# Index arithmetic in the semaphore waits of the adjacency packing and of the residual stage, and the layout of the Vector engine's per-tile packing block

A Trainium2 kernel in raw Bass, reviewed for correctness before it was run.

## The reference

~~~python
import numpy as np
import jax
import jax.numpy as jnp
def _softmax(x, axis=-1):
    return jax.nn.softmax(x, axis=axis)
def _gelu(x):
    return jax.nn.gelu(x, approximate=True)
def _silu(x):
    return jax.nn.silu(x)
def _sigmoid(x):
    return jax.nn.sigmoid(x)
def _layernorm(x, axis=-1, eps=1e-05):
    m = jnp.mean(x, axis=axis, keepdims=True)
    v = jnp.var(x, axis=axis, keepdims=True)
    return (x - m) / jnp.sqrt(v + eps)
def _scatter_add(tgt, idx, src, axis=0):
    return tgt.at[idx].add(src)
def _segment_sum(src, seg, n):
    return jax.ops.segment_sum(src, seg, n)
kernel_name = 'mk_adj_preln_d2_adj_r2_c1e627'
def setup_inputs(seed: int=0):
    np.random.seed(seed)
    _w = jnp.asarray
    def _rec_inputs():
        import jax
        import jax.numpy as jnp
        _gk = jax.random.key(seed)
        x = -0.000929 + 1 * jax.random.normal(jax.random.fold_in(_gk, 1), (8192, 128), jnp.float32)
        _w = (1.0 + jnp.arange(8192, dtype=jnp.float32)) ** (-0.5)
        _w = _w / _w.mean()
        _pij = jnp.clip(0.000244141 * _w[:, None] * _w[None, :], 0.0, 1.0)
        _a = jax.random.uniform(jax.random.fold_in(_gk, 2), (8192, 8192)) < _pij
        adj = _a.astype(jnp.int32)
        return (x, adj)
    x, adj = _rec_inputs()
    def _L0_gnn_setup():
        import jax, jax.numpy as jnp
        import numpy as np
        NEG_INF = -1000000000.0
        key = jax.random.key(seed)
        k1, k2, k3, k4 = jax.random.split(key, 4)
        N, Fin, Fout = (4096, 128, 128)
        h = jax.random.normal(k1, (N, Fin), dtype=jnp.float32)
        adj = jax.random.randint(k2, (N, N), 0, 2, dtype=jnp.int32)
        W = jax.random.normal(k3, (Fin, Fout), dtype=jnp.float32) * (1.0 / np.sqrt(Fin))
        a = jax.random.normal(k4, (2 * Fout,), dtype=jnp.float32) * (1.0 / np.sqrt(2 * Fout))
        return {'h': h, 'adj': adj, 'W': W, 'a': a}
    _L0_gnn_all = _L0_gnn_setup()
    _L0_gnn_in = {k: v for k, v in _L0_gnn_all.items() if k in ('W', 'a')}
    del _L0_gnn_all
    def _L1_gnn_setup():
        import jax, jax.numpy as jnp
        import numpy as np
        N = 4096
        D_IN = 128
        D_OUT = 128
        ALPHA = 0.2
        NEG = -9000000000000000.0
        key = jax.random.key(seed)
        k1, k2, k3, k4 = jax.random.split(key, 4)
        input = jax.random.normal(k1, (N, D_IN), dtype=jnp.float32)
        adj = jax.random.randint(k2, (N, N), 0, 2, dtype=jnp.int32)
        lim_w = 1.414 * np.sqrt(6.0 / (D_IN + D_OUT))
        W = jax.random.uniform(k3, (D_IN, D_OUT), jnp.float32, -lim_w, lim_w)
        lim_a = 1.414 * np.sqrt(6.0 / (2 * D_OUT + 1))
        a = jax.random.uniform(k4, (2 * D_OUT, 1), jnp.float32, -lim_a, lim_a)
        return {'input': input, 'adj': adj, 'W': W, 'a': a}
    _L1_gnn_all = _L1_gnn_setup()
    _L1_gnn_in = {k: v for k, v in _L1_gnn_all.items() if k in ('W', 'a')}
    del _L1_gnn_all
    return {'x': x, 'adj': adj, 'L0_gnn_W': _L0_gnn_in['W'], 'L0_gnn_a': _L0_gnn_in['a'], 'L1_gnn_W': _L1_gnn_in['W'], 'L1_gnn_a': _L1_gnn_in['a']}
def reference(x, adj, L0_gnn_W, L0_gnn_a, L1_gnn_W, L1_gnn_a):
    import jax
    import jax.numpy as jnp
    def _L0_gnn_ref(h, adj, W, a):
        import jax, jax.numpy as jnp
        import numpy as np
        NEG_INF = -1000000000.0
        Fout = W.shape[1]
        Wh = h @ W
        a1, a2 = (a[:Fout], a[Fout:])
        s_key = Wh @ a1
        s_qry = Wh @ a2
        e = jax.nn.leaky_relu(s_qry[:, None] + s_key[None, :], negative_slope=0.2)
        scores = jnp.where(adj > 0, e, jnp.float32(NEG_INF))
        attention = jax.nn.softmax(scores, axis=1)
        h_prime = attention @ Wh
        return jax.nn.elu(h_prime)
    def _L1_gnn_ref(input, adj, W, a):
        import jax, jax.numpy as jnp
        import numpy as np
        N = 4096
        D_IN = 128
        D_OUT = 128
        ALPHA = 0.2
        NEG = -9000000000000000.0
        h = input @ W
        a1 = a[:D_OUT, 0]
        a2 = a[D_OUT:, 0]
        e = (h @ a1)[:, None] + (h @ a2)[None, :]
        e = jnp.where(e > 0, e, ALPHA * e)
        e = jnp.where(adj > 0, e, NEG)
        attention = jax.nn.softmax(e, axis=1)
        h_prime = attention @ h
        return jax.nn.elu(h_prime)
    h = jnp.maximum(_layernorm(x, axis=-1), 0.0)
    x = x + _L0_gnn_ref(h, adj, L0_gnn_W, L0_gnn_a)
    h = jnp.maximum(_layernorm(x, axis=-1), 0.0)
    x = x + _L1_gnn_ref(h, adj, L1_gnn_W, L1_gnn_a)
    return x
_drawn_inputs = setup_inputs
def setup_inputs(seed=0):
    import zlib
    import numpy as np
    out = dict(_drawn_inputs(seed))
    spreads = {}
    factors = {}
    for name, (base, spread) in spreads.items():
        noise = np.random.default_rng([zlib.crc32(name.encode()), seed]).standard_normal(out[name].shape)
        drawn = base * np.exp(spread * noise) if base else spread * noise
        out[name] = jnp.asarray(drawn.astype(out[name].dtype))
    for name, factor in factors.items():
        out[name] = (out[name] * factor).astype(out[name].dtype)
    return out
~~~

## The kernel before

This version passed the check below.

Parts that the change does not touch are left out, as marked.

~~~python
from contextlib import ExitStack
import numpy as np
import concourse.bass as bass
from concourse import mybir
from concourse.alu_op_type import AluOpType as ALU
ACT = mybir.ActivationFunctionType
AX = mybir.AxisListType
F32 = mybir.dt.float32
BF16 = mybir.dt.bfloat16
I32 = mybir.dt.int32
U16 = mybir.dt.uint16
P = 128
WORD = 16
NW = P // WORD
FIND = 8
DEAL = 6
OPENING = ((1, 13), (2, 6), (3, 5), (2, 4), (4, 3), (4, 3))
Q, SLIM = 4, 2
CELLS = 16
RING = 4
CH = 4
EPS = 1e-5
ALPHA = 0.2
MASKED = -1e30
FLOOR = -1e28
BLOCK_CODE = 1 << WORD
CONSTANTS = 7
class Chain:
    def __init__(self, eng, sem):
        self.eng, self.sem, self.n = eng, sem, 0
    def done(self, ins):
        ins.then_inc(self.sem, 1)
        self.n += 1
    def wait(self):
        self.eng.wait_ge(self.sem, self.n)
    def link(self, ins):
        self.done(ins)
        self.wait()
    def restart(self):
        if self.n:
            self.wait()
            self.eng.sem_clear(self.sem)
            self.n = 0
def gat_two_layers(nc, x, adj, W0, a0, W1, a1, ident_c, code_c, bitmask_c, block_c, lane_c, iota_c, before_c, out):
    N, F = x.shape
    T = N // P
    T2 = T // 2
    NC2 = T // CH // 2
    LD = 4
    LW = N // LD
    BY_SCALAR = (1, 2)
    LB = LW // P
    VW = F + 3
    QC, KC, ONE = F, F + 1, F + 2
    VS = VW + 1
    opening = [o for k, o in enumerate(OPENING) if sum(n for n, _ in OPENING[:k + 1]) <= T]
    first_alike = sum(n for n, _ in opening)
    NO = len(opening)
    NP = NO + (T - first_alike) // Q
    SL = max(-(-T // g) * g for g in [SLIM, DEAL] + [g for _, g in opening])
    PW = NW + 1
    NG = -(-T // SLIM)
    table = nc.dram_tensor("value_table", [N, VS], F32, kind="Internal").ap()
    x1 = nc.dram_tensor("x_between_layers", [N, F], F32, kind="Internal").ap()
    layer_in, layer_out = [x, x1], [x1, out]
    with ExitStack() as ctx:
        def sb(name, shape, dt=F32):
            return ctx.enter_context(nc.sbuf_tensor(name, shape, dt))
        def sem(name):
            return ctx.enter_context(nc.semaphore(name))
        def sem2(name):
            return [sem(f"{name}{i}") for i in range(2)]
        ident = sb("ident", [P, P])
        ones = sb("ones", [P, P])
        code_f = sb("code_f", [P, NW])
        code = sb("code", [P, NW], BF16)
        bitmask = sb("bitmask", [P, P], U16)
        blockcode = sb("blockcode", [P, T])
        lane = sb("lane", [P, 1])
        iota = sb("iota", [P, P])
# ... lines 81 to 83 left out
        WT = sb("WT", [P, P])
# ... lines 85 to 93 left out
        adj_in = gathered[:, 0:LD * LW].bitcast(I32).rearrange("p (k n) -> p k n", k=LD)
        occ = sb("occ", [P, T])
        occ01 = sb("occ01", [P, T])
        base = sb("base", [P, T])
        cnt = sb("cnt", [P, 2])
        top = sb("top", [P, 2, NW, FIND])
# ... lines 100 to 113 left out
        nslots = sb("nslots", [1, T], I32)
        nset = sb("nset", [1, NP], I32)
        ngather = sb("ngather", [1, NG, NP], I32)
        load = sb("load", [1, T], I32)
        idxs = sb("idxs", [P, RING, CELLS], I32)
# ... lines 119 to 144 left out
        ps = ctx.enter_context(nc.psum_tensor("ps", [P, 8, 512], F32))
# ... lines 146 to 151 left out
        s_cen, s_var, s_std = sem2("s_cen"), sem2("s_var"), sem2("s_std")
        s_xin, s_h, s_hT, s_hTs = sem2("s_xin"), sem2("s_h"), sem2("s_hT"), sem2("s_hTs")
        s_wh, s_vrow, s_q, s_vs, s_tab = sem2("s_wh"), sem2("s_vrow"), sem2("s_q"), sem2("s_vs"), sem2("s_tab")
        s_sum, s_sumrep = sem("s_sum"), sem("s_sumrep")
        s_adj = [sem(f"s_adj{i}") for i in range(LD)]
        s_conv = [sem(f"s_conv{i}") for i in range(LD)]
        s_pack = [sem(f"s_pack{i}") for i in range(LD)]
        s_code, s_cntT, s_occ, s_cnt = sem2("s_code"), sem2("s_cntT"), sem("s_occ"), sem("s_cnt")
        s_relu, s_lane, s_items, s_dealt = sem("s_relu"), sem("s_lane"), sem("s_items"), sem("s_dealt")
        s_slots, s_packed, s_counted = sem("s_slots"), sem("s_packed"), sem("s_counted")
        s_idx, s_rows, s_zq = [[sem(f"{n}{r}") for r in range(RING)] for n in ("s_idx", "s_rows", "s_zq")]
        s_kr, s_kT, s_mb, s_mrep = [[sem(f"{n}{r}") for r in range(RING)] for n in ("s_kr", "s_kT", "s_mb", "s_mrep")]
        s_d, s_p, s_pv, s_fall, s_corr = [[sem(f"{n}{r}") for r in range(RING)] for n in ("s_d", "s_p", "s_pv", "s_fall", "s_corr")]
        s_qb, s_qrep, s_hmin, s_em, s_fin = sem("s_qb"), sem("s_qrep"), sem("s_hmin"), sem("s_em"), sem("s_fin")
        s_xres, s_out = sem2("s_xres"), sem2("s_out")
        s_held = sem("s_held")
        s_vchain, s_gchain = sem("s_vchain"), sem("s_gchain")
        class Tiles:
            def __init__(self, p):
                if isinstance(p, int) and p < NO:
                    self.first, (self.n, self.G) = sum(n for n, _ in opening[:p]), opening[p]
                else:
                    self.first, self.n, self.G = p * Q - (NO * Q - first_alike), Q, SLIM
            def cells(self, flat):
                return flat[:, 0:self.n * self.G * P].rearrange("p (t s i) -> p t s i", t=self.n, s=self.G)
        def each_set(eng, body):
            p = 0
            while p < NP:
                rounds = (NP - 2 - p) // RING if p > NO else 0
                if rounds < 1:
                    body(p, Tiles(p), p % RING, p % 2)
                    p += 1
                    continue
                with eng.Fori(0, rounds) as j:
                    for i in range(p, p + RING):
                        body(j * RING + i, Tiles(j * RING + i), i % RING, i % 2)
                p += rounds * RING
        def half(p):
            return p // 2
        def registers(eng, name, start):
            regs = [eng.alloc_register(f"{name}{r}") for r in range(RING)]
            for r in regs:
                eng.reg_mov(r, start)
            return regs
        def chunk(dram, c):
            return dram[bass.ds(c * (CH * P), CH * P), :].rearrange("(q p) f -> p q f", p=P)
        def credit(eng, *sems):
            for s in sems:
                eng.sem_inc(s, 1)
        def hold(eng, s, value):
            eng.wait_ge(s, value)
            eng.sem_inc(s_held, 1)
        block = ctx.enter_context(nc.Block())
        @block.sync
        def _(sp):
            for dst, src in ((ident, ident_c), (code_f, code_c), (bitmask, bitmask_c), (blockcode, block_c),
                             (lane, lane_c), (iota, iota_c), (lanes_before, before_c)):
                sp.dma_start(dst[:, :], src).then_inc(s_const, 16)
            for l, (W, a) in enumerate(((W0, a0), (W1, a1))):
                sp.dma_start(Wx[l][:, 0:F], W).then_inc(s_W, 16)
                with nc.allow_non_contiguous_dma(reason="256 numbers"):
                    sp.dma_start(acol[l][:, :], a.rearrange("(s p) -> p s", p=P)).then_inc(s_W, 16)
            def load_x(layer):
                with sp.Fori(0, NC2) as cc:
                    for b in range(2):
                        sp.wait_ge(s_cen[b], layer * NC2 + cc + 1)
                        sp.dma_start(xin[:, b], chunk(layer_in[layer], 2 * cc + b)).then_inc(s_xin[b], 16)
            def load_adj():
                with sp.Fori(0, T2) as tt:
                    for b in range(2):
                        t = 2 * tt + b
                        for k in range(LD):
                            sp.wait_ge(s_conv[k], t + 1)
                            sp.dma_start(adj_in[:, k], adj[bass.ds(t * P, P), k * LW:(k + 1) * LW]).then_inc(s_adj[k], 16)
            def rows_of(dram, S):
                return dram[bass.ds(S.first * P, S.n * P), :].rearrange("(t i) f -> i t f", t=S.n)
            def residual_and_store(layer):
                def store(p, b):
                    sp.wait_ge(s_fin, layer * NP + p + 3)
                    S = Tiles(p)
                    sp.dma_start(rows_of(layer_out[layer], S), obuf[:, b, 0:S.n]).then_inc(s_out[b], 16)
                def body(p, S, r, b):
                    sp.wait_ge(s_fin, layer * NP + p + 1)
                    sp.dma_start(xres[:, b, 0:S.n], rows_of(layer_in[layer], S)).then_inc(s_xres[b], 16)
                    if isinstance(p, int) and p == 0:
                        return
                    store(p - 1, 1 - b)
                each_set(sp, body)
                store(NP - 1, 1)
                for b in range(2):
                    sp.wait_ge(s_out[b], 16 * (NP // 2) * (layer + 1))
            load_x(0)
            load_adj()
# ... lines 245 to 248 left out
        def _(pool):
# ... lines 250 to 261 left out
            def gather(layer):
                for b in range(2):
                    pool.wait_ge(s_tab[b], 16 * NC2 * (layer + 1))
                def gather_group(S, r, g):
                    u = pool.snap(unit[r])
                    hold(pool, s_pv[r], u)
                    c = S.n * S.G
                    pool.tensor_copy(idxs[:, r, 0:c].rearrange("p (t s) -> p t s", t=S.n),
                                     idx[:, bass.ds(S.first, S.n), bass.ds(g * S.G, S.G)]).then_inc(s_idx[r], 1)
                    n = [pool.value_load(nslots[0:1, bass.ds(S.first + i, 1)], min_val=1, max_val=T) for i in range(S.n)]
                    hold(pool, s_idx[r], u)
                    for i in range(S.n):
                        for s in range(S.G):
# ... lines 275 to 298 left out
        def _(act):
            unit = registers(act, "act_unit", 1)
            landed = registers(act, "act_landed", 0)
            def project(layer):
# ... lines 303 to 313 left out
                def values(cc, b):
# ... lines 315 to 318 left out
                    else:
                        with act.If(c > 0):
                            hold(act, s_tab[b], 16 * c)
                    act.wait_ge(s_wh[b], c + 1)
                    act.wait_ge(s_vs[b], c + 1)
# ... lines 324 to 342 left out
            def attend(layer):
# ... lines 344 to 373 left out
                def first_score(p, S, r, b):
                    act.wait_ge(s_qrep, layer * NP + p + 1)
                    score(p, S, r, b, 0)
                    if not (isinstance(p, int) and p == NP - 1):
                        spread_query(Tiles(p + 1), 1 - b)
                def elu_exponential(p, S, b):
                    act.wait_ge(s_hmin, layer * NP + p + 1)
                    act.activation(hmin[:, b, 0:S.n], hmin[:, b, 0:S.n], ACT.Exp).then_inc(s_em, 1)
                def body(p, S, r, b):
                    if isinstance(p, int) and p == 0:
                        spread_query(S, 0)
                        first_score(p, S, r, b)
                        return
                    r1, b1, S1 = (r - 1) % RING, 1 - b, Tiles(p - 1)
                    if T <= S1.G:
                        first_score(p, S, r, b)
                        exponentials(S1, r1, b1)
                        elu_exponential(p - 1, S1, b1)
                        return
                    n = act.value_load(nset[0:1, bass.ds(p - 1, 1)], min_val=1, max_val=T)
                    with act.If(n > S1.G):
# ... lines 395 to 401 left out
                each_set(act, body)
                r, b, S = (NP - 1) % RING, (NP - 1) % 2, Tiles(NP - 1)
                exponentials(S, r, b)
                if T > S.G:
                    n = act.value_load(nset[0:1, NP - 1:NP], min_val=1, max_val=T)
                    with act.If(n > S.G):
                        later_groups(NP - 1, S, r, b, n)
                elu_exponential(NP - 1, S, b)
            def pack():
                def count(t, b):
                    act.wait_ge(s_occ, t + 1)
                    act.activation(occ01[:, :], occ[:, :], ACT.Sign, accum_out=cnt[:, b:b + 1]).then_inc(s_cnt, 1)
                def convert(t):
                    for i, k in enumerate(BY_SCALAR):
# ... lines 416 to 436 left out
        def _(dve):
            chain = Chain(dve, s_vchain)
            unit = registers(dve, "dve_unit", 1)
            def init():
                dve.memset(ones[:, :], 1.0).then_inc(s_memset, 1)
                chain.done(dve.memset(vrow[:, :, :, VW - 1:VS], 1.0))
                chain.done(dve.memset(acc[:, :, :, :], 0.0))
                dve.wait_ge(s_const, 16 * CONSTANTS)
                chain.link(dve.tensor_copy(code[:, :], code_f[:, :]))
# ... lines 446 to 454 left out
            def layernorm(layer):
                def centre(cc, b):
# ... lines 457 to 461 left out
                    chain.link(dve.tensor_reduce(total, xb, AX.X, ALU.add))
                    chain.link(dve.tensor_scalar(mean, total, 1.0 / F, None, ALU.mult))
                    dve.tensor_tensor(cb, xb, stat[:, b, 0, :, None].to_broadcast([P, CH, F]), ALU.subtract).then_inc(s_cen[b], 1)
                def scale(cc, b):
# ... lines 466 to 468 left out
                    dve.scalar_tensor_tensor(hrow[:, b], cen[:, b], 0.0, stat[:, b, 3, :, None].to_broadcast([P, CH, F]),
                                             ALU.max, ALU.mult).then_inc(s_h[b], 1)
                centre(0, 0)
                chain.restart()
# ... lines 473 to 487 left out
            def places(b):
                chain.link(dve.tensor_scalar(unused[:, :], iota[:, 0:FIND], cnt[:, b:b + 1], float(T * P), ALU.is_ge, ALU.mult))
                chain.link(dve.scalar_tensor_tensor(place[:, :], iota[:, 0:FIND], rank[:, 0:1], unused[:, :], ALU.add, ALU.add))
                chain.done(dve.tensor_scalar(to_lane[:, :], place[:, :], P - 1, None, ALU.bitwise_and))
                chain.done(dve.tensor_scalar(to_slot[:, :], place[:, :], P.bit_length() - 1, None, ALU.logical_shift_right))
                chain.wait()
                dve.tensor_tensor(at_lane[:, :, :], to_lane[:, :, None].to_broadcast([P, FIND, P]),
                                  iota[:, None, :].to_broadcast([P, FIND, P]), ALU.is_equal).then_inc(s_lane, 1)
            def largest(b):
                for w in range(NW):
                    chain.done(dve.max(top[:, b, w, :], codes[:, b, w, :]))
            def decode(b):
                chain.link(dve.tensor_copy(topi[:, :, :], top[:, b]))
                parts = topi[:, :, :].bitcast(U16).rearrange("p w (s h) -> p s w h", h=2)
                chain.done(dve.tensor_copy(item[:, :, 0:NW], parts[:, :, :, 0]))
                chain.done(dve.tensor_scalar(item[:, :, NW], parts[:, :, 0, 1], float(P), lane[:, 0:1], ALU.mult, ALU.add))
            def send_items():
                chain.link(dve.tensor_tensor(at_slot[:, :, :], to_slot[:, :, None].to_broadcast([P, FIND, DEAL]),
                                             iota[:, None, 0:DEAL].to_broadcast([P, FIND, DEAL]), ALU.is_equal))
                dve.tensor_tensor(items[:, :, :, :], item[:, :, None, :].to_broadcast([P, FIND, DEAL, PW]),
                                  at_slot[:, :, :, None].to_broadcast([P, FIND, DEAL, PW]), ALU.mult).then_inc(s_items, 1)
            def take_dealt():
                dve.wait_ge(s_dealt, dve.snap(deal))
                dve.reg_add(deal, deal, 1)
            def dealt_at(e):
                return dealt[:, bass.ds(e * DEAL, DEAL), :]
            dealt_ps = ps[:, 4, 0:DEAL * PW].rearrange("p (s w) -> p s w", s=DEAL)
            def keep_dealt(t, e):
                chain.done(dve.tensor_scalar(words[:, bass.ds(t, 1), bass.ds(e * DEAL, DEAL), :].rearrange("p t s w -> p (t s) w"),
                                             dealt_at(e)[:, :, 0:NW], -1.0, float(2 ** WORD - 1), ALU.mult, ALU.add))
                chain.done(dve.tensor_copy(idx[:, bass.ds(t, 1), bass.ds(e * DEAL, DEAL)].rearrange("p t s -> p (t s)"),
                                           dealt_at(e)[:, :, NW]))
            def next_deal():
                chain.link(dve.tensor_scalar(to_slot[:, :], to_slot[:, :], -float(DEAL), None, ALU.add))
            def further_deals(t, b):
                n = dve.value_load(load[0:1, bass.ds(t, 1)], min_val=0, max_val=2 * T)
                chain.restart()
                with dve.If(n > FIND):
# ... lines 526 to 528 left out
                        with dve.Fori(1, deals) as e:
                            next_deal()
                            send_items()
                            take_dealt()
                            chain.link(dve.tensor_copy(dealt_at(e), dealt_ps))
                            chain.restart()
                    if T > FIND:
                        with dve.If(rounds > 1):
                            with dve.Fori(1, rounds):
                                for w in range(NW):
                                    chain.done(dve.match_replace(codes[:, b, w, :], top[:, b, w, :], codes[:, b, w, :], 0.0))
                                more = cnt[:, b:b + 1]
                                chain.done(dve.tensor_scalar(more, more, -float(FIND), None, ALU.add))
                                chain.done(dve.tensor_scalar(rank[:, :], rank[:, :], float(FIND), None, ALU.add))
                                chain.wait()
                                places(b)
                                largest(b)
                                chain.wait()
                                decode(b)
                                chain.restart()
                                with dve.Fori(0, deals) as e:
                                    send_items()
                                    take_dealt()
                                    chain.done(dve.tensor_tensor(dealt_at(e), dealt_at(e), dealt_ps, ALU.add))
                                    next_deal()
                                    chain.restart()
                    with dve.If(deals > 1):
                        with dve.Fori(1, deals) as e:
                            keep_dealt(t, e)
                            chain.restart()
            def pack():
                def convert(t, k):
                    dve.wait_ge(s_adj[k], 16 * (t + 1))
                    dve.wait_ge(s_pack[k], t + 1)
                    dve.tensor_scalar(a01[:, k, :], adj_in[:, k, :], 0.0, None, ALU.is_gt).then_inc(s_conv[k], 1)
                def count_slots(t, b):
                    pc = ps[:, 2 + b, :]
                    dve.wait_ge(s_cntT[b], half(t) + 1)
                    with nc.allow_low_precision(reason="small whole numbers"):
                        chain.done(dve.tensor_reduce(nfind[0:1, bass.ds(t, 1)], pc[0:1, 0:P], AX.X, ALU.max))
                    chain.done(dve.tensor_scalar(total[:, 0:1], pc[0:1, P + 1:P + 2], float(P - 1), None, ALU.add))
                    chain.done(dve.tensor_copy(rank[:, :], pc[:, P:P + 1]))
                    chain.wait()
                    chain.link(dve.tensor_scalar(total[:, 1:2], total[:, 0:1], P.bit_length() - 1, None, ALU.logical_shift_right))
                    chain.link(dve.tensor_scalar(nslots[0:1, bass.ds(t, 1)], total[:, 1:2], 1.0, None, ALU.max))
                    chain.done(dve.scalar_tensor_tensor(load[0:1, bass.ds(t, 1)], total[:, 1:2], float(FIND - DEAL), nfind[0:1, bass.ds(t, 1)],
                                                        ALU.add, ALU.max))
                def keep_slots(t, b):
                    take_dealt()
                    chain.link(dve.tensor_copy(dealt_at(0), dealt_ps))
                    if T > min(FIND, DEAL):
                        further_deals(t, b)
                    keep_dealt(t, 0)
                def body(t, b, before, after):
                    pk = ps[:, 1 - b, 0:T * NW]
                    if after:
                        convert(t, 0)
                    if before:
                        for k in range(LD):
                            dve.wait_ge(s_pack[k], t + 1)
                        if not isinstance(t, int) or t > 1:
                            dve.wait_ge(s_cnt, t - 1)
                        dve.tensor_reduce(occ[:, :], pk.rearrange("p (c w) -> p c w", w=NW), AX.X, ALU.max).then_inc(s_occ, 1)
                        dve.wait_ge(s_occ, t)
                    if before:
                        chain.done(dve.scalar_tensor_tensor(base[:, :], occ[:, :], 0.0, blockcode[:, :], ALU.is_gt, ALU.mult))
                        chain.wait()
                        dve.tensor_tensor(codes[:, 1 - b], pk.rearrange("p (c w) -> p w c", w=NW),
                                          base[:, None, :].to_broadcast([P, NW, T]), ALU.add).then_inc(s_code[1 - b], 1)
                    if before:
                        hold(dve, s_code[1 - b], half(t - 1) + 2)
                        largest(1 - b)
                        if not (isinstance(t, int) and t == 1):
                            keep_slots(t - 2, b)
                        count_slots(t - 1, 1 - b)
                        places(1 - b)
                        decode(1 - b)
                        chain.wait()
                        send_items()
                    if after:
                        convert(t, 3)
                    chain.restart()
                body(0, 0, False, True)
                body(1, 1, True, True)
                with dve.Fori(0, T2 - 1) as j:
                    for i in (2, 3):
                        body(2 * j + i, i % 2, True, True)
                body(T, 0, True, False)
                keep_slots(T - 1, 1)
                opened = [Tiles(p) for p in range(NO)]
                runs = [(S.first, S.first + S.n, p, S.n, S.G) for p, S in enumerate(opened)]
                if NP > NO:
                    runs.append((first_alike, T, NO, Q, SLIM))
                for t0, t1, p0, n, G in runs:
                    chain.done(dve.tensor_reduce(nset[:, p0:p0 + (t1 - t0) // n],
                                                 nslots[:, t0:t1].rearrange("o (p i) -> o p i", i=n), AX.X, ALU.max))
                chain.link(dve.memset(rows[:, 0], 0.0))
                dve.sem_inc(s_packed, 1)
                for t0, t1, p0, n, G in runs:
                    groups, sets = -(-T // G), (t1 - t0) // n
                    clip = scratch[0:1, 0:groups * (t1 - t0)].rearrange("o (g t) -> o g t", g=groups)
                    chain.link(dve.scalar_tensor_tensor(clip, iota[0:1, 0:groups, None].to_broadcast([1, groups, t1 - t0]), -float(G),
                                                        nslots[:, None, t0:t1].to_broadcast([1, groups, t1 - t0]), ALU.mult, ALU.add))
                    chain.link(dve.tensor_scalar(clip, clip, 0.0, float(G), ALU.max, ALU.min))
                    count = gsum[:, 0:groups * sets].rearrange("o (g p) -> o g p", g=groups)
                    chain.link(dve.tensor_reduce(count, clip.rearrange("o g (p i) -> o g p i", i=n), AX.X, ALU.add))
                    chain.link(dve.tensor_scalar(ngather[:, 0:groups, p0:p0 + sets], count, 16.0, None, ALU.mult))
                dve.sem_inc(s_counted, 1)
                for r in range(1, RING):
# ... lines 638 to 640 left out
            def attend(layer):
                def mask_and_max(p, S, r, b, g):
# ... lines 643 to 650 left out
                    x = sc[:, b, 0:c * P]
                    chain.link(dve.scalar_tensor_tensor(x, bits[:, 0:c * P], MASKED, x, ALU.mult, ALU.add))
                    chain.link(dve.scalar_tensor_tensor(x, x, ALPHA, x, ALU.mult, ALU.max))
                    dve.tensor_reduce(kr[:, b, 0:S.n], S.cells(sc[:, b]).rearrange("p t s i -> p t i s"), AX.X, ALU.max).then_inc(s_kr[r], 1)
                def row_max(S, r, b, first):
# ... lines 656 to 664 left out
                        dve.tensor_tensor(m_fall[:, b, 0:S.n], run, new, ALU.subtract).then_inc(s_fall[r], 1)
                        dve.wait_ge(s_fall[r], u)
                        chain.link(dve.tensor_copy(run, new))
                    dve.tensor_copy(mb[:, b, 0:S.n], run[:, :, None].to_broadcast([P, S.n, P])).then_inc(s_mb[r], 1)
                def less_max(S, r, b, later=False):
                    u = dve.snap(unit[r])
                    if later:
                        dve.wait_ge(s_corr[r], u)
                    dve.wait_ge(s_fall[r], u)
                    dve.wait_ge(s_mrep[r], u)
                    x = S.cells(sc[:, b])
                    dve.tensor_tensor(x, x, mrep[b][:, 0:S.n, None, :].to_broadcast([P, S.n, S.G, P]), ALU.subtract).then_inc(s_d[r], 1)
                    dve.reg_add(unit[r], unit[r], 1)
                def accumulate(S, r, b):
                    dve.wait_ge(s_pv[r], dve.snap(unit[r]))
                    for i in range(S.n):
                        chain.done(dve.scalar_tensor_tensor(acc[:, b, i, :], acc[:, b, i, :], corr[:, b, i:i + 1],
                                                            prod[b][:, i, :], ALU.mult, ALU.add))
                    chain.wait()
                def normalise(S, r, b):
                    accumulate(S, r, b)
                    total, miss, over, x = acc[:, b, 0:S.n, ONE], empty[:, b, 0:S.n], den[:, b, 0:S.n], num[:, b, 0:S.n]
                    chain.link(dve.tensor_scalar(miss, total, 0.0, None, ALU.is_equal))
                    chain.done(dve.scalar_tensor_tensor(over, miss, float(N), total, ALU.mult, ALU.add))
                    for i in range(S.n):
                        chain.done(dve.scalar_tensor_tensor(x[:, i, :], sumrep[:, 0:F], empty[:, b, i:i + 1],
                                                            acc[:, b, i, 0:F], ALU.mult, ALU.add))
                    chain.wait()
                    chain.link(dve.reciprocal(over, over))
                    for i in range(S.n):
                        chain.done(dve.tensor_scalar(x[:, i, :], x[:, i, :], den[:, b, i:i + 1], None, ALU.mult))
                    chain.wait()
                    dve.tensor_scalar(hmin[:, b, 0:S.n], x, 0.0, None, ALU.min).then_inc(s_hmin, 1)
                def add_residual(p, S, b):
                    x = num[:, b, 0:S.n]
                    dve.wait_ge(s_em, layer * NP + p + 1)
                    chain.link(dve.scalar_tensor_tensor(x, x, 0.0, hmin[:, b, 0:S.n], ALU.max, ALU.add))
                    dve.wait_ge(s_xres[b], 16 * (layer * (NP // 2) + half(p) + 1))
                    if layer or not isinstance(p, int) or p > 1:
                        dve.wait_ge(s_out[b], 16 * (layer * (NP // 2) + half(p)))
                    dve.scalar_tensor_tensor(obuf[:, b, 0:S.n], x, -1.0, xres[:, b, 0:S.n], ALU.add, ALU.add).then_inc(s_fin, 1)
                def body(p, S, r, b):
                    r1, b1, later = (r - 1) % RING, 1 - b, not (isinstance(p, int) and p == 0)
                    S1 = Tiles(p - 1) if later else None
                    mask_and_max(p, S, r, b, 0)
                    if later:
                        normalise(S1, r1, b1)
                    row_max(S, r, b, True)
                    if later:
                        add_residual(p - 1, S1, b1)
                    less_max(S, r, b)
                    n = dve.value_load(nset[0:1, bass.ds(p, 1)], min_val=1, max_val=T)
                    chain.restart()
                    if T > S.G:
                        with dve.If(n > S.G):
                            with dve.Fori(1, (n + S.G - 1) // S.G) as g:
                                accumulate(S, r, b)
                                mask_and_max(p, S, r, b, g)
                                row_max(S, r, b, False)
                                less_max(S, r, b, True)
                                chain.restart()
                each_set(dve, body)
                S = Tiles(NP - 1)
                normalise(S, (NP - 1) % RING, (NP - 1) % 2)
                add_residual(NP - 1, S, (NP - 1) % 2)
                chain.restart()
            credit(dve, *s_h, *s_cen, *s_conv, *s_code, s_fin, s_fin)
            init()
            layernorm(0)
            value_sums(0)
            dve.wait_ge(s_slots, 2)
            pack()
            attend(0)
            layernorm(1)
            value_sums(1)
            attend(1)
        @block.tensor
        def _(pe):
# ... lines 743 to 754 left out
                pe.wait_ge(s_was, 4)
            def project(layer):
                def transposes(cc, b):
                    c = layer * NC2 + cc
                    pe.wait_ge(s_h[b], c + 2)
                    pe.wait_ge(s_hTs[b], c + 1)
                    for q in range(CH):
                        ins = pe.transpose(ps[:, b, q * P:(q + 1) * P], hrow[:, b, q, :], ident[:, :])
                    ins.then_inc(s_hT[b], 1)
                def products(cc, b):
                    c = layer * NC2 + cc
                    pe.wait_ge(s_hTs[b], c + 2)
                    pe.wait_ge(s_vrow[b], c + 1)
                    for q in range(CH):
                        ins = pe.matmul(ps[:, 2 + 2 * b + q // 2, (q % 2) * 256:(q % 2) * 256 + F + 2],
                                        hT[:, b, q * P:(q + 1) * P], Wx[layer][:, :], start=True, stop=True)
                    ins.then_inc(s_wh[b], 1)
                transposes(0, 0)
                with pe.Fori(0, NC2 - 1) as cc:
                    transposes(cc, 1)
                    products(cc, 0)
                    transposes(cc + 1, 0)
                    products(cc, 1)
                transposes(NC2 - 1, 1)
                products(NC2 - 1, 0)
                products(NC2 - 1, 1)
                for b in range(2):
                    pe.wait_ge(s_vs[b], NC2 * (layer + 1) + 1)
                for q in range(CH):
                    ins = pe.matmul(ps[:, 7, 0:VW], ones[:, :], vsum[:, q, 0:VW], start=(q == 0), stop=(q == CH - 1))
                ins.then_inc(s_sum, 1)
                pe.wait_ge(s_sumrep, layer + 1)
            def pack():
                def words_of(t, b):
                    third = not isinstance(t, int) or t > 1
                    if third:
                        deal_out()
                    pe.wait_ge(s_code[b], half(t) + 1)
                    for k in range(LD):
                        pe.wait_ge(s_conv[k], t + 2)
                        for c in range(LB):
                            at = (k * LB + c) * NW
                            ins = pe.matmul(ps[:, b, at:at + NW], a01[:, k, c * P:(c + 1) * P], code[:, :],
                                            start=True, stop=True)
                        ins.then_inc(s_pack[k], 1)
                        if k == 0 and (third or t == 1):
                            counts_of(t - 1, 1 - b)
                        if k == 0 and third:
                            further_deals(t - 2)
                def counts_of(t, b):
                    pe.wait_ge(s_cnt, t + 1)
                    n = cnt[:, b:b + 1]
                    pe.transpose(ps[0:1, 2 + b, 0:P], n, ident[:, :])
                    pe.matmul(ps[:, 2 + b, P:P + 1], lanes_before[:, :], n, start=True, stop=True)
                    pe.matmul(ps[0:1, 2 + b, P + 1:P + 2], n, ones[:, 0:1], start=True, stop=True).then_inc(s_cntT[b], 1)
                def deal_out():
                    d, u = pe.snap(deal), pe.snap(turn)
                    pe.wait_ge(s_items, d)
                    pe.wait_ge(s_lane, u)
                    for s in range(FIND):
                        ins = pe.matmul(ps[:, 4, 0:DEAL * PW], at_lane[:, s, :], items[:, s].rearrange("p d w -> p (d w)"),
                                        start=(s == 0), stop=(s == FIND - 1))
                    ins.then_inc(s_dealt, 1)
                    pe.reg_add(deal, deal, 1)
                def further_deals(t):
                    if T <= min(FIND, DEAL):
                        pe.reg_add(turn, turn, 1)
                        return
                    n = pe.value_load(load[0:1, bass.ds(t, 1)], min_val=0, max_val=2 * T)
                    with pe.If(n > FIND):
                        rounds = (pe.value_load(nfind[0:1, bass.ds(t, 1)], min_val=0, max_val=T) + FIND - 1) // FIND
                        deals = (pe.value_load(nslots[0:1, bass.ds(t, 1)], min_val=1, max_val=T) + DEAL - 1) // DEAL
                        with pe.If(deals > 1):
                            with pe.Fori(1, deals):
                                deal_out()
# ... lines 830 to 848 left out
            def attend(layer):
                def group(S, r, b, first_of=None):
                    u = pe.snap(unit[r])
                    if first_of is not None and not (isinstance(first_of, int) and first_of == NP - 1):
                        spread_query(first_of + 1, 1 - b)
                    pe.wait_ge(s_kr[r], u)
# ... lines 855 to 869 left out
                def spread_query(p, b):
                    pe.wait_ge(s_qb, layer * NP + p + 1)
                    for i in range(Tiles(p).n):
                        ins = pe.matmul(qrep[b][:, i, :], qb[:, b, i, :], ident[:, :], start=True, stop=True)
# ... lines 874 to 891 left out
def kernel(x, adj, L0_gnn_W, L0_gnn_a, L1_gnn_W, L1_gnn_a):
# ... lines 893 to 895 left out
    T = x.shape[0] // P
# ... lines 897 to 911 left out
    args = [nc.dram_tensor(k, a.shape, mybir.dt.from_np(a.dtype), kind="ExternalInput").ap() for k, a in arrays.items()]
    out = nc.dram_tensor("out_x", x.shape, F32, kind="ExternalOutput").ap()
    gat_two_layers(nc, *args, out)
    return run_bass_kernel_spmd(nc, [arrays], core_ids=[0]).results[0]["out_x"]
~~~

## The change

The change tidies the two-layer graph-attention kernel. The helper `half(p)`, which only returned `p // 2`, goes away, and each wait that used it spells out the division. In the packing body of the Vector engine, three consecutive `if before:` blocks become one, and a `chain.done(...)` followed by `chain.wait()` becomes `chain.link(...)`. The instruction stream of every engine is meant to stay as it was.

~~~diff
--- before.py
+++ after.py
@@ -185,10 +185,8 @@
                 with eng.Fori(0, rounds) as j:
                     for i in range(p, p + RING):
                         body(j * RING + i, Tiles(j * RING + i), i % RING, i % 2)
                 p += rounds * RING
-        def half(p):
-            return p // 2
         def registers(eng, name, start):
             regs = [eng.alloc_register(f"{name}{r}") for r in range(RING)]
             for r in regs:
                 eng.reg_mov(r, start)
@@ -562,9 +560,9 @@
                     dve.wait_ge(s_pack[k], t + 1)
                     dve.tensor_scalar(a01[:, k, :], adj_in[:, k, :], 0.0, None, ALU.is_gt).then_inc(s_conv[k], 1)
                 def count_slots(t, b):
                     pc = ps[:, 2 + b, :]
-                    dve.wait_ge(s_cntT[b], half(t) + 1)
+                    dve.wait_ge(s_cntT[b], t // 2 + 1)
                     with nc.allow_low_precision(reason="small whole numbers"):
                         chain.done(dve.tensor_reduce(nfind[0:1, bass.ds(t, 1)], pc[0:1, 0:P], AX.X, ALU.max))
                     chain.done(dve.tensor_scalar(total[:, 0:1], pc[0:1, P + 1:P + 2], float(P - 1), None, ALU.add))
                     chain.done(dve.tensor_copy(rank[:, :], pc[:, P:P + 1]))
@@ -589,15 +587,12 @@
                         if not isinstance(t, int) or t > 1:
                             dve.wait_ge(s_cnt, t - 1)
                         dve.tensor_reduce(occ[:, :], pk.rearrange("p (c w) -> p c w", w=NW), AX.X, ALU.max).then_inc(s_occ, 1)
                         dve.wait_ge(s_occ, t)
-                    if before:
-                        chain.done(dve.scalar_tensor_tensor(base[:, :], occ[:, :], 0.0, blockcode[:, :], ALU.is_gt, ALU.mult))
-                        chain.wait()
+                        chain.link(dve.scalar_tensor_tensor(base[:, :], occ[:, :], 0.0, blockcode[:, :], ALU.is_gt, ALU.mult))
                         dve.tensor_tensor(codes[:, 1 - b], pk.rearrange("p (c w) -> p w c", w=NW),
                                           base[:, None, :].to_broadcast([P, NW, T]), ALU.add).then_inc(s_code[1 - b], 1)
-                    if before:
-                        hold(dve, s_code[1 - b], half(t - 1) + 2)
+                        hold(dve, s_code[1 - b], (t - 1) // 2 + 2)
                         largest(1 - b)
                         if not (isinstance(t, int) and t == 1):
                             keep_slots(t - 2, b)
                         count_slots(t - 1, 1 - b)
@@ -698,11 +693,11 @@
                 def add_residual(p, S, b):
                     x = num[:, b, 0:S.n]
                     dve.wait_ge(s_em, layer * NP + p + 1)
                     chain.link(dve.scalar_tensor_tensor(x, x, 0.0, hmin[:, b, 0:S.n], ALU.max, ALU.add))
-                    dve.wait_ge(s_xres[b], 16 * (layer * (NP // 2) + half(p) + 1))
+                    dve.wait_ge(s_xres[b], 16 * (layer * (NP // 2) + p // 2 + 1))
                     if layer or not isinstance(p, int) or p > 1:
-                        dve.wait_ge(s_out[b], 16 * (layer * (NP // 2) + half(p)))
+                        dve.wait_ge(s_out[b], 16 * (layer * (NP // 2) + p // 2))
                     dve.scalar_tensor_tensor(obuf[:, b, 0:S.n], x, -1.0, xres[:, b, 0:S.n], ALU.add, ALU.add).then_inc(s_fin, 1)
                 def body(p, S, r, b):
                     r1, b1, later = (r - 1) % RING, 1 - b, not (isinstance(p, int) and p == 0)
                     S1 = Tiles(p - 1) if later else None
@@ -788,9 +783,9 @@
                 def words_of(t, b):
                     third = not isinstance(t, int) or t > 1
                     if third:
                         deal_out()
-                    pe.wait_ge(s_code[b], half(t) + 1)
+                    pe.wait_ge(s_code[b], t // 2 + 1)
                     for k in range(LD):
                         pe.wait_ge(s_conv[k], t + 2)
                         for c in range(LB):
                             at = (k * LB + c) * NW
~~~

## The check

The check is the build for the chip, then a run in the instruction-level simulator with its race detector on. The run must end, and the outputs must be finite and agree with the reference within bounds. The ways it can end:

A. it passes
B. a data race: two accesses to the same memory (SBUF, PSUM or DRAM) that nothing orders, a PSUM bank conflict among them
C. a semaphore race: a wait that different increments can meet, or an increment or clear that is not ordered with a wait and can change what the wait sees
D. deadlock or hang: instructions wait on each other for ever, whether the build finds the cycle, the simulator stops, or the run times out
E. NaN or inf turns up in an output or on the way
F. wrong values: finite, but they differ from the reference by more than the check allows
G. a read of memory that was never written or still holds another tile's data, or an access out of bounds
H. the build refuses the kernel: no space, an operand or instruction that the hardware rules do not allow, or a check of the builder such as low-precision accumulation
I. the chip stops the program with an error

## The review, before the run

The version before passed, so the question is whether any engine's instruction stream or any wait value differs.

**Division and precedence.** `half(p)` was `return p // 2`. In `t // 2 + 1`, `(t - 1) // 2 + 2` and `layer * (NP // 2) + p // 2 + 1`, the `//` binds tighter than `+`. The one compound argument, `t - 1`, keeps its parentheses. Loop values such as `2 * j + i` received the same `//` inside the helper, so the register expressions are the same.

**s_code.** T is 64. `credit` gives each parity 1, and each tile adds 1 to its own parity.
- At t = 1 the hold on `s_code[0]` wants 0 // 2 + 2 = 2, which is the credit plus tile 0.
- At t = 2 the hold on `s_code[1]` wants 1 // 2 + 2 = 2.
- At t = 64 it wants 63 // 2 + 2 = 33, which is 32 odd tiles plus the credit.
- TensorE's `pe.wait_ge(s_code[b], t // 2 + 1)` passes on the credit for t = 0 and 1. At t = 2 it needs 2, so bank `b` is rewritten only after the `codes` read of tile 0.

**s_cntT.** `counts_of` increments `s_cntT[b]` once per tile of that parity. `t // 2 + 1` is therefore exactly this tile's count, from 1 up to 32.

**s_xres and s_out.** The opening covers 16 tiles in 6 sets, so NP = 6 + 48 / 4 = 18 and NP // 2 = 9.
- Set p of layer l needs 16 · (9l + p // 2 + 1) on `s_xres[b]`. That is every load of its parity up to its own.
- `s_out[b]` needs 16 · (9l + p // 2), which is every earlier store from that half of `obuf`.
- SP issues the store of p − 2 in its body for p − 1, before the load for p, so no cycle forms.
- `add_residual` receives `p - 1` as its own parameter `p`, so the inlined `p // 2` names the right set.

**Merged blocks.** Nothing stood between the three `if before:` blocks, and `before` is a Python bool that nothing reassigns. The order remains: `s_pack` waits, `s_cnt` wait, `tensor_reduce` into `occ`, `dve.wait_ge(s_occ, t)`, `base`, `codes`, hold, `largest`. The `if after:` blocks at the two ends did not move.

**Same-engine hazards.** The Trainium skill's VectorE page says program order alone does not make a read after a write safe there.
- `occ` into `base` is still covered by `dve.wait_ge(s_occ, t)`.
- `base` into `codes` is covered by `chain.link`, whose body is `self.done(ins)` then `self.wait()`, exactly the pair it replaces. The chain's count `n` advances by 1 in both versions, so later waits and `restart()` see the same numbers.
- `codes` into `largest` is covered by the hold.
- Overwriting `occ` while ScalarE reads it is still prevented by `dve.wait_ge(s_cnt, t - 1)`.

**PSUM.** `pk` is read from bank `1 - b` after all four `s_pack[k]` waits, while TensorE fills bank `b`. Neither the addresses nor the flags changed.

**Shapes, dtypes, numerics, initialisation.** No operand, constant or allocation changed.

**Least trusted place.** The removal of `half` itself deserves the least trust. A call surviving in an unprinted line would raise a NameError during the build. The printed source has five calls: `count_slots`, the packing body, two in `add_residual`, and `words_of`. All five are replaced. The other waits counted by parity that are printed use `cc`, `c`, `NC2` or `NP // 2`, and the ring waits use `unit[r]`, so another caller is unlikely.

Chances: A 97%, B 0.4%, C 0.4%, D 0.4%, E 0.1%, F 0.3%, G 0.1%, H 1.2%, I 0.1%.

Forecast: A.

## The result

The version passed the check.

## Why

The version passed, and the printed lines explain why: the change alters how the code is written, but no wait value, instruction or instruction order that is printed.

**The inlined division.** The helper was `return p // 2`. Each of its five printed calls becomes the same `//` on the same argument. `//` binds tighter than `+`, and the one compound argument keeps its parentheses: `hold(dve, s_code[1 - b], (t - 1) // 2 + 2)`.

The input has 8192 rows, so T is 64. `credit` puts 1 on each parity of `s_code`.
- In `body(1, 1, True, True)` the hold wants 2 on `s_code[0]`: the credit plus tile 0.
- In `body(T, 0, True, False)` it wants 33 on `s_code[1]`: the credit plus 32 odd tiles.

Had the parentheses been lost, `t - 1 // 2 + 2` would be t + 2, which is 3 in `body(1, 1, True, True)`. The Vector engine would wait there first. The increment it lacks belongs to tile 2, which the same engine issues two bodies later, at t = 3. That would be a deadlock (not run).

Had the `+ 2` become `+ 1`, the credit alone would meet the first hold of each parity. `largest(1 - b)` could then read `codes` before the write was complete (not run).

**TensorE's wait.** `pe.wait_ge(s_code[b], t // 2 + 1)` passes on the credit for t = 0 and 1. At t = 2 it needs tile 0's increment. This orders the Vector engine's read of bank `b` before TensorE fills the bank again.

**The merged blocks.** `before` is a Python bool that nothing reassigns, and no statement stood between the three `if before:` blocks. `body(0, 0, False, True)` still skips them all.

Had the `codes` instruction slipped out of the block, tile 0's body would add a stray increment to `s_code[1]`. Every later wait on that parity would then be one too weak. At t = 3, TensorE's wait on `s_code[1]` would be met without tile 1's increment (not run).

**`chain.link`.** Its body is `self.done(ins)` and then `self.wait()`, which is the pair it replaces. `base` is therefore still complete before `codes` reads it, and `n` still advances by 1. With `chain.done` alone, no wait would order that read after the write (not run). The `occ` to `base` step keeps `dve.wait_ge(s_occ, t)`.

**The residual stage.** NP is 6 + 48 / 4 = 18, so each layer has 9 sets per parity. `16 * (layer * (NP // 2) + p // 2)` asks for all earlier stores of that parity and no more.

Had plain `p` stood in the `s_out` wait, set 2 of layer 0 would ask for 32 on `s_out[0]`, where only set 0's 16 can have arrived. The wait comes first in the Vector engine's code. Set 2's store on SP needs the `s_fin` increment that follows that wait, so the two would wait on each other (not run).

**What the evidence does not settle.** The left-out lines cannot be read. The pass shows that no call of the removed name was reached while the kernel was built. Equality with the previous instruction stream is argued from the text; no comparison of the built programs is shown.

## On a chip

Nothing shown is a run on a chip. By the code, the change sends the chip the same instructions and wait values as the earlier version, so it should add no risk of its own; whether the earlier version runs clean there is open. The Trainium skill's PSUM page says that two engines touching one bank and quadrant at once raise an error and mostly corrupt data, so the unchanged bank hand-offs through `s_pack` and `s_code` are among the things a chip run would still have to confirm.

## The review in hindsight

The forecast was right. The deciding step was to treat the change as a question of equal instruction streams and close it piece by piece: operator precedence, the one compound argument, the body of `chain.link`, and the absence of any statement between the merged blocks. It then checked the counts with numbers at both ends of the tile loop.

It also looked for the failure most natural to deleting a helper, a surviving call. It counted five printed calls against five replacements and kept a small chance for the build to fail. Its closing inference, "so another caller is unlikely", was a likelihood and was stated as one; the printed lines alone could not settle it.

There is no real flaw.

## What to carry to other kernels

When a helper is inlined into semaphore waits, check precedence and parentheses at each site, then work out the first and last wait values against the credits and increments. Count the calls of the removed name against the replacements. When conditional blocks are merged or a signal and its wait are folded into one call, confirm that nothing stood between them and that the wait survives: the Trainium skill's VectorE page says that program order on that engine does not make a read after a write safe.
